# A change to a kernel

A Trainium2 kernel in raw Bass. Each change is traced through the code before it is run; then its result is given, and at the end why.

## The inputs

The reference program's inputs, by name, type and shape:

~~~text
L0_attn_x: float32 [4, 1024, 128]
L0_attn_W_qkv_v: float32 [32, 128]
L0_attn_W_qkv_u: float32 [384, 32]
L0_attn_W_o_v: float32 [32, 128]
L0_attn_W_o_u: float32 [128, 32]
L0_ffn_gate_w1: float32 [128, 128]
L0_ffn_gate_b1: float32 [128]
L0_ffn_gate_w2: float32 [8, 128]
L0_ffn_gate_b2: float32 [8]
L0_ffn_W1: float32 [512, 128]
L0_ffn_b1: float32 [512]
L0_ffn_W2: float32 [128, 512]
L0_ffn_b2: float32 [128]
L0_ffn_TW1: float32 [8, 512, 128]
L0_ffn_Tb1: float32 [8, 512]
L0_ffn_TW2: float32 [8, 128, 512]
L0_ffn_Tb2: float32 [8, 128]
L1_attn_Wq: float32 [128, 128]
L1_attn_Wk: float32 [128, 128]
L1_attn_Wv: float32 [128, 128]
L1_ffn_Wqkv: float32 [6, 128, 3072]
L1_ffn_q_scale: float32 [6, 64]
L1_ffn_k_scale: float32 [6, 64]
L1_ffn_Wo: float32 [6, 1024, 128]
L1_ffn_ln_g: float32 [6, 128]
L1_ffn_ln_b: float32 [6, 128]
L1_ffn_W1: float32 [6, 128, 682]
L1_ffn_b1: float32 [6, 682]
L1_ffn_W2: float32 [6, 341, 128]
L1_ffn_b2: float32 [6, 128]
~~~

## The kernel

This version passes the check below. Parts that the changes do not touch are left out, as marked.

~~~python
from contextlib import ExitStack
import concourse.bass as bass
import numpy as np
from concourse import mybir
F32 = mybir.dt.float32
BF16 = mybir.dt.bfloat16
ALU = mybir.AluOpType
ACT = mybir.ActivationFunctionType
AX_X = mybir.AxisListType.X
P = 128
BATCH, SEQ, DIM = 4, 1024, 128
TOKENS = BATCH * SEQ
# ... lines 13 to 16 left out
HEADS = 16
HD = DIM // HEADS
RANK = 32
FF, EXPERTS = 512, 8
DEPTH, DH, WIN = 6, 64, 32
INNER = HEADS * DH
# ... lines 23 to 32 left out
FIRST = 1
def ds(start, n):
    return bass.ds(start, n)
# ... lines 36 to 51 left out
    nc.tensor.matmul(stat[:, 1, :], ones[:, :], sq[:, :], start=True, stop=True).then_inc(ln["var"], 1)
# ... lines 53 to 65 left out
def build(nc, A, out_dram):
    with ExitStack() as whole:
        def keep(name, shape, dt=F32):
            return whole.enter_context(nc.sbuf_tensor(name, shape, dt))
        XT = keep("XT", [P, TOKENS])
        X0 = 0
        ident = keep("ident", [P, P])
        ones = keep("ones", [P, P])
        eps = keep("eps", [P, 1])
# ... lines 75 to 88 left out
        with ExitStack() as ctx:
            vals = ctx.enter_context(nc.sbuf_tensor("a1_vals", [P, TILES, HEADS, HD + 1], F32))
            attn = ctx.enter_context(nc.sbuf_tensor("a1_attn", [P, TILES, DIM], F32))
# ... lines 92 to 95 left out
        with ExitStack() as ctx:
            vals = ctx.enter_context(nc.sbuf_tensor("a2_vals", [P, TILES, HEADS, HD + 1], F32))
            attn = ctx.enter_context(nc.sbuf_tensor("a2_attn", [P, TILES, DIM], F32))
# ... lines 99 to 101 left out
        XS = keep("XS", [P, BATCH * (SEQ + 1)])
        windowed(nc, A, XT, ident, ones, eps, XS)
        last_norm(nc, XT, XS, ones, eps, out_dram)
def project(nc, A, tag, XT, X0, vals, q_parts, k_parts, low_rank):
    with ExitStack() as ctx:
        def sb(name, shape, dt=F32):
            return ctx.enter_context(nc.sbuf_tensor(f"{tag}p_{name}", shape, dt))
# ... lines 109 to 113 left out
        part = sb("part", [P, 2, 3, CH], BF16)
# ... lines 115 to 122 left out
        with nc.Block() as block:
            @block.sync
            def _(sp):
# ... lines 126 to 132 left out
                for c in range(CHUNKS):
                    b, col = c // 2, c % 2 * CH
# ... lines 135 to 191 left out
def attention(nc, A, tag, vals, attn, q_parts, k_parts, ident, causal):
    with ExitStack() as ctx:
        def sb(name, shape, dt=F32):
            return ctx.enter_context(nc.sbuf_tensor(f"{tag}_{name}", shape, dt))
# ... lines 196 to 229 left out
        v_ready, consts, cast, zeroed = sem("v_ready"), sem("consts", 0), sem("cast"), sem("zeroed")
# ... lines 231 to 438 left out
def finish(nc, A, tag, XT, X0, attn, ident, ones, eps, low_rank):
    with ExitStack() as ctx:
        def sb(name, shape, dt=F32):
            return ctx.enter_context(nc.sbuf_tensor(f"{tag}f_{name}", shape, dt))
# ... lines 443 to 503 left out
def expert_ffn(nc, A, XT, X0, ones, eps):
    WC = 2 * FF + FF // P + 1
    B1, B2 = 2 * FF, 2 * FF + FF // P
    with ExitStack() as ctx:
        def sb(name, shape, dt=F32):
            return ctx.enter_context(nc.sbuf_tensor(f"ffn_{name}", shape, dt))
# ... lines 510 to 518 left out
        hid = sb("hid", [P, CH])
# ... lines 520 to 522 left out
        gate = sb("gate", [P, EXPERTS])
# ... lines 524 to 535 left out
        with nc.Block() as block:
# ... lines 537 to 576 left out
            def _(act):
                act.wait_ge(weights, 96)
                with act.Fori(0, BATCH) as b:
# ... lines 580 to 585 left out
                    for half in range(2):
                        for f in range(4):
                            act.wait_ge(u_done, b * 8 + (half * 4 + f + 1) + FIRST)
                            act.wait_ge(y_done, b * 2 + half + FIRST)
                            nc.scalar.activation(u[:, f, :], p_u[:, f % 2, :], ACT.Gelu_apprx_tanh,
                                                 bias=merged[:, B1 + f:B1 + f + 1]).then_inc(u_kept, 1)
# ... lines 592 to 621 left out
def windowed(nc, A, XT, ident, ones, eps, XS):
    PAIR = 2 * P
    PPL = TOKENS // PAIR
    PPB = SEQ // PAIR
    PAIRS = DEPTH * PPL
# ... lines 627 to 629 left out
    with ExitStack() as ctx:
        def sb(name, shape, dt=F32):
            return ctx.enter_context(nc.sbuf_tensor(f"w_{name}", shape, dt))
        sem = semaphores(nc, ctx, "w")
        wk = sb("wk", [P, INNER])
        wq = sb("wq", [P, INNER])
        wv = sb("wv", [P, INNER])
        wo = sb("wo", [P, INNER // P, DIM])
# ... lines 638 to 643 stand in the diff
        tabk = sb("tabk", [P, 2, PAIR])
        notfirst = sb("notfirst", [P, PPB])
        center = sb("center", [P, P])
        headsum = sb("headsum", [P, 2, WIN])
        headcast = sb("headcast", [P, 8, P], BF16)
        maskb = sb("maskb", [P, PPB, CH], BF16)
        identb = sb("identb", [P, P], BF16)
        xg = sb("xg", [P, PAIR])
# ... lines 652 to 658 left out
        nrm = sb("nrm", [P, 4, HEADS])
# ... lines 660 to 666 left out
        rkb = sb("rkb", [P, PAIR], BF16)
# ... lines 668 to 672 left out
        probs = sb("probs", [P, 4, 2, QH, 2 * WIN])
        probsT = sb("probsT", [P, 4, 2, QH, 2, WIN])
# ... lines 675 to 681 stand in the diff
        rsh = sb("rsh", [P, PAIR])
        gl = sb("gl", [P, 3, PAIR])
        hid = sb("hid", [P, 3, PAIR])
        p_a = ctx.enter_context(nc.psum_tensor("w_pa", [P, 4, CH], F32))
        p_r = [ctx.enter_context(nc.psum_tensor(f"w_pr{j}", [P, 2, PAIR], F32)) for j in range(3)]
        p_c = ctx.enter_context(nc.psum_tensor("w_pc", [P, 2, PAIR], F32))
# ... lines 688 to 695 left out
        FFN = (("g", 0, 0, 0), ("g", 1, 0, 1), ("g", 2, 1, 0), ("a", 2, 1, 1), ("a", 0, 2, 0), ("a", 1, 2, 1))
        def s_of(g):
            return p_a[:, g, :].rearrange("p (t c j) -> p t c j", t=2, c=QH)
        def o_of(w):
# ... lines 700 to 709 stand in the diff
            *(f"{k}{j}" for k in ("rk", "kt") for j in range(4)),
            *(f"unit{u}" for u in range(8)), *(f"read{u}" for u in range(8)), *(f"sin{u}" for u in range(8)), *(f"sq{u}" for u in range(8)),
            *(f"add{u}" for u in range(8)), *(f"v{k}" for k in range(4)), *(f"vk{k}" for k in range(4)),
            *(f"{k}{g}" for k in ("mx", "nm", "ex", "den", "rden", "pn", "pt") for g in range(4)))})
        S["x2"] = sem("x2", FIRST + PPL)
        def col(m):
            return m % PPL * PAIR + m % PPL // PPB
        with nc.Block() as block:
            @block.sync
            def _(sp):
                sp.dma_start(rot[:, :, :], A["c_rot"]).then_inc(S["consts"], 16)
                sp.dma_start(ksum[:, :, :], A["c_wmask"]).then_inc(S["consts"], 16)
                sp.dma_start(qT[:, 0:4, :], A["c_headcast"]).then_inc(S["consts"], 16)
                sp.dma_start(headsum[:, :, :], A["c_headsum"]).then_inc(S["consts"], 16)
                for dst, name in ((notfirst, "c_notfirst"), (center, "c_center"), (scales, "w_scales")):
                    sp.dma_start(dst[:, :], A[name]).then_inc(S["consts"], 16)
                def load_k(l):
                    sp.dma_start(wk[:, :], A["w_k"][l]).then_inc(S["wk"], 16)
                def load_q(l):
                    sp.dma_start(wq[:, :], A["w_q"][l]).then_inc(S["wq"], 16)
                def load_v(l):
                    sp.dma_start(wv[:, :], A["w_v"][l]).then_inc(S["wv"], 16)
                def load_o(l):
                    sp.dma_start(wo[:, :, :], A["w_o"][l]).then_inc(S["wo"], 16)
                def load_1(l):
                    sp.dma_start(w1[:, :], A["w_1"][l]).then_inc(S["w1"], 16)
# ... lines 736 to 741 stand in the diff
                def shift_v(m):
                    sp.wait_ge(S["vk1"], m + 1 + FIRST)
                    sp.dma_start(Vp[WIN:P, 0, :], V[0:P - WIN, 0, :]).then_inc(S["vshift"], 16)
# ... lines 745 to 751 stand in the diff
                    carry_v(m0)
                    shift_v(m0)
# ... lines 754 to 769 stand in the diff
                        sp.wait_ge(S["unit7"], m0 + PPL + FIRST)
                        load_q(l + 1)
                    carry_v(m0 + PPL - 1)
                    shift_v(m0 + PPL - 1)
                    if l + 1 < DEPTH:
                        sp.wait_ge(S["v3"], m0 + PPL + FIRST)
                        load_v(l + 1)
            @block.gpsimd
            def _(pool):
# ... lines 779 to 785 stand in the diff
                    lo = m % PPB * PAIR
                    at = m // PPL * 4 + 2 * a
                    nc.gpsimd.tensor_tensor(
                        tab[:, :, :], rot[:, 2 * a:2 * a + 2, ds(lo, PAIR)],
                        scales[:, ds(at, 2)].unsqueeze(2).broadcast_to([P, 2, PAIR]), ALU.mult).then_inc(S[done], 1)
                def table_q(m):
                    pool.wait_ge(S["sin7"], m + FIRST)
                    pool.wait_ge(S["read7"], m + FIRST)
                    table(tabq, 0, m, "tabq")
                def table_k(m):
                    pool.wait_ge(S["sin3"], m + FIRST)
                    pool.wait_ge(S["read3"], m + FIRST)
                    table(tabk, 1, m, "tabk")
                def rotate(u, m):
# ... lines 800 to 809 left out
                    nc.gpsimd.tensor_tensor((ksum if u < 4 else qT)[:, b:b + 2, :], cosb[:, u % 4, :, :],
                                            sinb[:, u % 4, :, :], ALU.add).then_inc(S[f"add{u}"], 1)
                def copy_x(m):
                    pool.wait_ge(S["x2"], m + 1 + FIRST)
                    pool.wait_ge(S["v3"], m + FIRST)
                    nc.gpsimd.tensor_copy(xg[:, :], XS[:, ds(col(m), PAIR)]).then_inc(S["xg"], 1)
                def carry_k(m):
                    pool.wait_ge(S["scored"], m + FIRST)
                    nc.gpsimd.tensor_tensor(
                        kT[:, :, 0:WIN], kT[:, :, PAIR:PAIR + WIN],
                        notfirst[:, ds(m % PPB, 1)].unsqueeze(2).broadcast_to([P, 8, WIN]),
                        ALU.mult).then_inc(S["kcarry"], 1)
                def scale_probs(g, m):
                    pool.wait_ge(S[f"rden{g}"], m + 1 + FIRST)
# ... lines 824 to 830 stand in the diff
                            rotate(u, n)
                    if attend:
                        for g in ORDER:
                            scale_probs(g, n - 1)
                    if early:
                        table_q(n + 1)
                        copy_x(n + 1)
                        for u in range(4):
                            rotate(u, n + 1)
                        if more:
                            table_k(n + 2)
                table_k(0)
                table_q(0)
                pool.wait_ge(S["xs"], 4 + FIRST)
                copy_x(0)
# ... lines 846 to 858 stand in the diff
                    if u < 4:
                        w = wk
                        if u == 0:
                            pe.wait_ge(S["x2"], m + 1 + FIRST)
                            pe.wait_ge(S["wk"], m // PPL * 16 + 16)
                        pe.wait_ge(*((S[f"vk{u + 1}"], m + FIRST) if u < 3 else (S["sq0"], m + 1 + FIRST)))
                    else:
                        w = wq
                        if u == 4:
                            pe.wait_ge(S["wq"], m // PPL * 16 + 16)
# ... lines 869 to 874 left out
                def norms(m):
                    pe.wait_ge(S["sq7"], m + 1 + FIRST)
                    for a in (1, 0):
                        for j in range(2):
                            for c in range(QH):
                                u = 4 * (1 - a) + 2 * j + c // 2
                                mm = nc.tensor.matmul(N2_BANK[32 * c:32 * c + 32, a, :], headsum[:, j, :],
                                                      sq[:, u, c % 2, :], start=j == 0, stop=j == 1,
                                                      skip_group_check=True)
                    mm.then_inc(S["n2"], 1)
                def turn_norms(m):
                    pe.wait_ge(S["n2c"], m + 1 + FIRST)
                    pe.wait_ge(S["sq6"], m + 1 + FIRST)
                    for a in range(2):
                        for t in range(2):
# ... lines 890 to 899 stand in the diff
                                                 three[:, t, :, :].rearrange("p a h -> p (a h)"), ident[:, :])
                    mm.then_inc(S["kturned"], 1)
                def spread_norms(m, after_ffn):
                    pe.wait_ge(S["rkb"], m + 1 + FIRST)
                    for k in range(4):
# ... lines 905 to 911 stand in the diff
                            mm = nc.tensor.matmul(RK_BANK[k][:, j, :], headcast[:, 2 * k + j, :],
                                                  rkb[:, :], start=True, stop=True)
                        mm.then_inc(S[f"rk{k}"], 1)
                def project_v(m):
                    pe.wait_ge(S["xg"], m + 1 + FIRST)
                    pe.wait_ge(S["wv"], m // PPL * 16 + 16)
                    for k in range(4):
# ... lines 919 to 923 left out
                        nc.tensor.matmul(V_BANK[k][:, :, :].rearrange("p a b -> p (a b)"), xg[:, t * P:(t + 1) * P],
# ... lines 925 to 946 left out
                def values(m):
# ... lines 948 to 964 left out
                                                skip_group_check=True)
                    mm.then_inc(S["valued"], 1)
# ... lines 967 to 973 stand in the diff
                        mm = nc.tensor.matmul(p_c[:, 0, :], wo[:, p, :], oT[:, p, :, :].rearrange("p t q -> p (t q)"),
                                              start=p == 0, stop=p == HEADS // 2 - 1)
# ... lines 976 to 993 stand in the diff
                                pe.wait_ge(S[("gl01", "hid2", "hid")[bank]], m + FIRST)
# ... lines 995 to 1041 stand in the diff
                pe.wait_ge(S["cleared"], 1 + FIRST)
                pe.wait_ge(S["cast"], 1 + FIRST)
                pe.wait_ge(S["cast2"], 1 + FIRST)
# ... lines 1045 to 1058 stand in the diff
                def square(u, m):
                    act.wait_ge(S[f"read{u}"], m + 1 + FIRST)
                    if u == 0:
                        act.wait_ge(S["n2"], m + FIRST)
                    nc.scalar.square(sq[:, u, :, :], UNIT_BANK[u][:, :, :]).then_inc(S[f"sq{u}"], 1)
                def exps(g, t, m):
# ... lines 1065 to 1067 left out
                    for c in range(QH):
                        op = nc.scalar.activation(probs[:, g, t, c, :], s_of(g)[:, t, c, :], ACT.Exp,
                                                  bias=nm[:, g, t, c:c + 1],
# ... lines 1071 to 1073 left out
                def keep_norms(m):
                    act.wait_ge(S["n2"], m + 1 + FIRST)
                    act.wait_ge(S["nturned"], m + FIRST)
                    nc.scalar.copy(n2[:, :, :], N2_BANK[:, :, :]).then_inc(S["n2c"], 1)
                def norm_root(m):
                    act.wait_ge(S["nrm"], m + 1 + FIRST)
                    act.wait_ge(S["rn"], m + FIRST)
                    nc.scalar.activation(rn0[:, :, :], nrm[:, :, :], ACT.Ln).then_inc(S["lnn"], 1)
                    act.wait_ge(S["lnn"], m + 1 + FIRST)
                    nc.scalar.activation(rn0[:, :, :], rn0[:, :, :], ACT.Exp, scale=-0.5).then_inc(S["rn0"], 1)
                def square_x(m):
                    act.wait_ge(S["xc"], m + 1 + FIRST)
                    nc.scalar.square(xsq[:, :], xc[:, :]).then_inc(S["xsq"], 1)
# ... lines 1087 to 1093 stand in the diff
                    nc.scalar.preload_act_table(ACT.Gelu)
                    act.wait_ge(S["vecs"], m // PPL * 16 + 16)
                    act.wait_ge(S["hid"], m + FIRST)
                    for k in range(3):
                        act.wait_ge(S["f1" if k == 2 else "f0"], m + 1 + FIRST)
                        n = KCH[k][1] - KCH[k][0]
                        op = nc.scalar.activation(gl[0:n, k, :], F_BANK[k // 2][0:n, k % 2, :], ACT.Gelu,
                                                  bias=vecs[0:n, 7 + k:8 + k])
                        if k:
                            op.then_inc(S[("gl01", "gl")[k - 1]], 1)
                def keep_out(m):
                    act.wait_ge(S["valued"], m + 1 + FIRST)
# ... lines 1106 to 1109 left out
                def keep_v(m):
                    for k in range(4):
                        act.wait_ge(S[f"v{k}"], m + 1 + FIRST)
                        if k == 0:
                            act.wait_ge(S["valued"], m + FIRST)
                        if k == 2:
# ... lines 1116 to 1122 stand in the diff
                    if late:
                        square(4, n)
                    if attend:
                        exps(2, 0, n - 1)
                    if late:
                        square(5, n)
                    if attend:
                        exps(2, 1, n - 1)
                    if late:
                        square(6, n)
# ... lines 1133 to 1144 stand in the diff
                        norm_root(n)
# ... lines 1146 to 1153 stand in the diff
                        keep_v(n)
# ... lines 1155 to 1173 stand in the diff
                nc.vector.memset(XS[0:64, :].rearrange("p (b s) -> p b s", s=BCOLS)[:, :, SEQ:BCOLS], 0.0)
                for b in range(BATCH):
                    nc.vector.tensor_copy(XS[0:64, b * BCOLS:b * BCOLS + SEQ], XT[0:64, b * SEQ:(b + 1) * SEQ])
                    nc.vector.tensor_copy(XS[64:128, b * BCOLS + 1:(b + 1) * BCOLS],
                                          XT[64:128, b * SEQ:(b + 1) * SEQ]).then_inc(S["xs"], 1)
                nc.vector.tensor_copy(identb[:, :], ident[:, :]).then_inc(S["cast"], 1)
                dve.wait_ge(S["consts"], 7 * 16)
                nc.vector.tensor_copy(headcast[:, :, :].rearrange("p a f -> p (a f)"),
                                      qT[:, 0:4, :].rearrange("p a f -> p (a f)"))
                nc.vector.tensor_copy(maskb[:, :, :].rearrange("p a f -> p (a f)"),
                                      ksum[:, :, :].rearrange("p a f -> p (a f)")).then_inc(S["cast2"], 1)
                dve.wait_ge(S["cast2"], 1 + FIRST)
                dve.wait_ge(S["cleared"], 1 + FIRST)
# ... lines 1187 to 1196 left out
                def maximum(g, m):
# ... lines 1198 to 1204 left out
                    nc.vector.scalar_tensor_tensor(
                        nm[:, g, :, :].rearrange("p t c -> p (t c)"), mx[:, g, :], -1.0,
                        scale_of(g).rearrange("p t c -> p (t c)"), ALU.mult, ALU.mult).then_inc(S[f"nm{g}"], 1)
# ... lines 1208 to 1214 left out
                def turn_probs(g, m):
                    dve.wait_ge(S[f"pn{g}"], m + 1 + FIRST)
                    dve.wait_ge(S["valued"], m + FIRST)
# ... lines 1218 to 1241 stand in the diff
                    nc.vector.scalar_tensor_tensor(rsh[:, :], rsh[:, :], -0.5, rs0[:, :], ALU.mult,
                                                   ALU.mult).then_inc(S["rsh"], 1)
                    dve.wait_ge(S["xr"], m + 1 + FIRST)
                    dve.wait_ge(S["rsh"], m + 1 + FIRST)
# ... lines 1246 to 1252 stand in the diff
                    dve.wait_ge(S["rn0"], m + FIRST)
                    src = T_BANK[:, :, :].rearrange("p a (t c r) -> p (a t) c r", t=2, c=QH)[:, :, :, 0:4]
                    nc.vector.tensor_scalar(nrm[:, :, :].rearrange("p a (c r) -> p a c r", c=QH), src, 1e-24, None,
                                            ALU.max).then_inc(S["nrm"], 1)
                def norm_newton(m):
                    dve.wait_ge(S["rn0"], m + 1 + FIRST)
                    nc.vector.tensor_tensor(rnh[:, :, :], nrm[:, :, :], rn0[:, :, :], ALU.mult).then_inc(S["rna"], 1)
                    dve.wait_ge(S["rna"], m + 1 + FIRST)
                    nc.vector.scalar_tensor_tensor(rnh[:, :, :], rnh[:, :, :], -0.5, rn0[:, :, :], ALU.mult,
                                                   ALU.mult).then_inc(S["rnh"], 1)
                    dve.wait_ge(S["rnh"], m + 1 + FIRST)
                    nc.vector.scalar_tensor_tensor(rn[:, :, :], rnh[:, :, :], 1.5, rn0[:, :, :], ALU.add,
                                                   ALU.mult).then_inc(S["rn"], 1)
# ... lines 1266 to 1281 left out
                    nc.vector.tensor_copy(rkb[:, :], p_c[:, 0, :]).then_inc(S["rkb"], 1)
                def scale_k(m):
                    for k in range(4):
# ... lines 1285 to 1289 left out
                        nc.vector.tensor_tensor(kT[:, b, WIN:WIN + PAIR], ksum[:, b, :], RK_BANK[k][:, :, :],
                                                ALU.mult).then_inc(S[f"kt{k}"], 1)
# ... lines 1292 to 1295 left out
                def gate(m):
                    dve.wait_ge(S["out"], m + FIRST)
                    for k in (2, 0, 1):
                        dve.wait_ge(S["f2" if k < 2 else "f1"], m + 1 + FIRST)
                        dve.wait_ge(S["gl"], m + 1 + FIRST)
                        n = KCH[k][1] - KCH[k][0]
                        bank, at = (1, 1) if k == 2 else (2, k)
                        op = nc.vector.scalar_tensor_tensor(hid[0:n, k, :], F_BANK[bank][0:n, at, :],
# ... lines 1304 to 1336 stand in the diff
                    if late:
                        norm_newton(n)
                        split_norms(n)
                    if attend:
                        denominator(1, n - 1)
                        denominator(3, n - 1)
                    if late:
                        keep_scale(n)
                    if attend:
                        turn_probs(1, n - 1)
# ... lines 1347 to 1371 stand in the diff
            return ctx.enter_context(nc.sbuf_tensor(f"last_{name}", shape, dt))
        sem = semaphores(nc, ctx, "last")
        resid, sq, sd = sb("resid", [P, CH]), sb("sq", [P, CH]), sb("sd", [P, CH])
        stat = ctx.enter_context(nc.psum_tensor("last_stat", [P, 2, CH], F32))
        ln = {k: sem(f"ln_{k}") for k in ("resid", "mean", "sq", "var", "sd", "inv", "cent", "out")}
# ... lines 1377 to 1403 left out
def shape_constants():
# ... lines 1405 to 1410 left out
    before = np.where(c[None, :] < r[:, None], f32(-1e30), f32(0))
# ... lines 1412 to 1418 left out
    notfirst = np.ones((P, pairs), f32)
    notfirst[:, 0] = 0
    center = (ident - f32(1.0 / DIM)).astype(f32)
# ... lines 1422 to 1446 left out
def layout(i):
# ... lines 1448 to 1458 left out
    w2 = np.zeros((DEPTH, 3 * P, DIM), np.float32)
# ... lines 1460 to 1491 left out
def kernel(**inputs):
# ... lines 1493 to 1497 left out
    A = {k[3:]: nc.dram_tensor(k, v.shape, mybir.dt.from_np(v.dtype), kind="ExternalInput").ap()
# ... lines 1499 to 1503 left out
~~~

## The check

Each version is built for the chip and then run in the instruction-level simulator with its race detector on. The run must end, and the outputs must be finite and agree with the reference within bounds. A version can fail by a data race, a semaphore race, a deadlock, NaN or inf, wrong values, a read of memory that it has not written, or a refusal by the build. The simulator fills memory that was never written with NaN and refuses most reads of bytes that still belong to an earlier tile. The race detector takes semaphore waits and drains, with what follows from them, as order. Queue order serves between TensorE's matmuls and transposes, except in the row-tile case below; on another engine it does not order a compute instruction's write after an earlier compute instruction's read, whatever the distance. It also counts as data races, when nothing orders them, two engines on one PSUM bank and 32-partition quadrant, reads included; two matmuls from different row tiles of one tiling mode into one bank and quadrant; and two Pool instructions in which different Q7 cores both read or both write the same 16 partitions, the cores being counted from each operand's start partition. A wait on an engine's compute instruction covers its earlier compute instructions. Most reads of SBUF or PSUM bytes last written under another tensor's name are refused, padding included.

## Change 1, to the kernel above

~~~diff
--- before.py
+++ after.py
@@ -638,6 +638,7 @@
         w1 = sb("w1", [P, 2 * DI])
         w2 = sb("w2", [P, 3, DIM])
         vecs = sb("vecs", [P, 10])
+        vecn = sb("vecn", [P, 2])
         scales = sb("scales", [P, DEPTH * 4])
         rot = sb("rot", [P, 4, SEQ])
         tabq = sb("tabq", [P, 2, PAIR])
@@ -675,7 +676,7 @@
         V = sb("V", [P, 2, INNER])
         Vp = sb("Vp", [P, 2, INNER])
         oT = sb("oT", [P, HEADS // 2, 2, P])
-        x1 = sb("x1", [P, PAIR + 1])
+        xo = sb("xo", [P, PAIR])
         xc = sb("xc", [P, PAIR])
         xsq = sb("xsq", [P, PAIR])
         rs0 = sb("rs0", [P, PAIR])
@@ -700,10 +701,10 @@
             return p_a[:, w, :].rearrange("p (b t q) -> p b t q", b=HEADS // 2, t=2)
         def scale_of(g):
             return rqs[:, :, :, g % 2 * 2 + g // 2]
-        LOADS = ("consts", "wk", "wq", "wv", "wo", "w1", "w2", "vecs", "vcarry", "vshift")
+        LOADS = ("consts", "wk", "wq", "wv", "wo", "w1", "w2", "vecs", "vecn", "vcarry", "vshift")
         S = {k: sem(k, 0) for k in LOADS}
         S.update({k: sem(k) for k in (
-            "cleared", "cast", "cast2", "xs", "tabq", "tabk", "xg", "kcarry", "scored", "valued", "y", "x1p", "x1",
+            "cleared", "cast", "cast2", "xs", "tabq", "tabk", "xg", "kcarry", "scored", "valued", "y", "x1",
             "cx", "xc", "xsq", "var", "lnv", "rs0", "rsv", "rsh", "xr", "xn1", "xn", "f0", "f1", "f2", "gl01",
             "gl", "hid2", "hid", "out", "rqs", "ok", "n2", "n2c", "nturned", "nrm", "lnn", "rn0", "rna", "rnh",
             "rn", "hi", "rest", "mid", "three", "kturned", "rkb",
@@ -736,6 +737,8 @@
                 def load_2(l):
                     sp.dma_start(w2[:, :, :], A["w_2"][l]).then_inc(S["w2"], 16)
                     sp.dma_start(vecs[:, :], A["w_vecs"][l]).then_inc(S["vecs"], 16)
+                def load_n(l):
+                    sp.dma_start(vecn[:, :], A["w_vecs"][l][:, 0:2]).then_inc(S["vecn"], 16)
                 def carry_v(m):
                     sp.wait_ge(S["valued"], m + FIRST)
                     sp.dma_start(Vp[0:WIN, 0, :], V[P - WIN:P, 1, :]).then_inc(S["vcarry"], 16)
@@ -745,7 +748,7 @@
                     sp.dma_start(Vp[0:WIN, 1, :], V[P - WIN:P, 0, :]).then_inc(S["vshift"], 16)
                     sp.wait_ge(S["vk3"], m + 1 + FIRST)
                     sp.dma_start(Vp[WIN:P, 1, :], V[0:P - WIN, 1, :]).then_inc(S["vshift"], 16)
-                load_k(0), load_q(0), load_v(0), load_o(0), load_1(0), load_2(0)
+                load_k(0), load_q(0), load_v(0), load_o(0), load_1(0), load_2(0), load_n(0)
                 sp.wait_ge(S["cleared"], 1 + FIRST)
                 for l in range(DEPTH):
                     m0 = l * PPL
@@ -754,16 +757,21 @@
                     if l:
                         sp.wait_ge(S["y"], m0 + FIRST)
                         load_o(l)
-                        sp.wait_ge(S["f2"], m0 + FIRST)
-                        load_1(l)
                     carry_v(m0 + 1)
                     shift_v(m0 + 1)
                     if l:
+                        sp.wait_ge(S["xn"], m0 + FIRST)
+                        load_n(l)
+                        sp.wait_ge(S["f2"], m0 + FIRST)
+                        load_1(l)
+                    carry_v(m0 + 2)
+                    shift_v(m0 + 2)
+                    if l:
                         sp.wait_ge(S["x2"], m0 + PPL + FIRST)
                         load_2(l)
-                    with sp.Fori(0, PPL - 3) as i:
-                        carry_v(i + (m0 + 2))
-                        shift_v(i + (m0 + 2))
+                    with sp.Fori(0, PPL - 4) as i:
+                        carry_v(i + (m0 + 3))
+                        shift_v(i + (m0 + 3))
                     if l + 1 < DEPTH:
                         sp.wait_ge(S["unit3"], m0 + PPL + FIRST)
                         load_k(l + 1)
@@ -779,7 +787,6 @@
                 for tile in (V, Vp):
                     nc.gpsimd.memset(tile[:, :, :], 0.0)
                 nc.gpsimd.memset(three[:, :, :, :], 0.0)
-                nc.gpsimd.memset(x1[:, :], 0.0)
                 nc.gpsimd.memset(kT[:, :, :], 0.0).then_inc(S["cleared"], 1)
                 pool.wait_ge(S["consts"], 7 * 16)
                 def table(tab, a, m, done):
@@ -824,7 +831,7 @@
                     p = probs[:, g, :, :, :].rearrange("p t c j -> p (t c) j")
                     nc.gpsimd.tensor_tensor(p, p, rden[:, g, :].unsqueeze(2).broadcast_to([P, 2 * QH, 2 * WIN]),
                                             ALU.mult).then_inc(S[f"pn{g}"], 1)
-                def turn(n, attend, finish, late, early, more=True):
+                def turn(n, attend, late, early, more=True):
                     if late:
                         carry_k(n)
                         for u in range(4, 8):
@@ -846,13 +853,14 @@
                 for u in range(4):
                     rotate(u, 0)
                 table_k(1)
-                turn(0, False, False, True, True)
-                turn(1, True, False, True, True)
-                with nc.Fori(0, PAIRS - 4, engines=bass.OrderedEngineSet([pool.engine]), hint_back_edge=True) as i:
-                    turn(i + 2, True, True, True, True)
-                turn(PAIRS - 2, True, True, True, True, more=False)
-                turn(PAIRS - 1, True, True, True, False)
-                turn(PAIRS, True, True, False, False)
+                turn(0, False, True, True)
+                turn(1, True, True, True)
+                turn(2, True, True, True)
+                with nc.Fori(0, PAIRS - 5, engines=bass.OrderedEngineSet([pool.engine]), hint_back_edge=True) as i:
+                    turn(i + 3, True, True, True)
+                turn(PAIRS - 2, True, True, True, more=False)
+                turn(PAIRS - 1, True, True, False)
+                turn(PAIRS, True, False, False)
             @block.tensor
             def _(pe):
                 def unit(u, m):
@@ -890,10 +898,10 @@
                             mm = nc.tensor.transpose(T_BANK[:, a, t * P:(t + 1) * P], n2[:, a, t * P:(t + 1) * P],
                                                      ident[:, :])
                     mm.then_inc(S["nturned"], 1)
-                def turn_back(m, after_ffn):
+                def turn_back(m, mixing):
                     pe.wait_ge(S["three"], m + 1 + FIRST)
-                    if after_ffn:
-                        pe.wait_ge(S["rsv"], m - 1 + FIRST)
+                    if mixing:
+                        pe.wait_ge(S["x1"], m - 1 + FIRST)
                     pe.wait_ge(S["rkb"], m + FIRST)
                     for t in range(2):
                         mm = nc.tensor.transpose(p_c[:, 0, t * P:(t + 1) * P],
@@ -905,7 +913,7 @@
                         if k == 3:
                             pe.wait_ge(S["kt0"], m + 1 + FIRST)
                         elif after_ffn:
-                            pe.wait_ge(S[("gl01", "hid2", "hid")[k]], m - 1 + FIRST)
+                            pe.wait_ge(S[("gl01", "hid2", "hid")[k]], m - 2 + FIRST)
                         else:
                             pe.wait_ge(S[("sq7", "n2c", "nrm")[k]], m + 1 + FIRST)
                         for j in range(2):
@@ -967,7 +975,7 @@
                 def mix(m, has_next):
                     pe.wait_ge(S["wo"], m // PPL * 16 + 16)
                     pe.wait_ge(S["ok"], m + 1 + FIRST)
-                    pe.wait_ge(S["x2"], m + PPL + FIRST)
+                    pe.wait_ge(S["x1"], m + FIRST)
                     if has_next:
                         pe.wait_ge(S["rkb"], m + 2 + FIRST)
                     for p in range(HEADS // 2):
@@ -976,18 +984,18 @@
                     mm.then_inc(S["y"], 1)
                 def centre(m):
                     pe.wait_ge(S["x1"], m + 1 + FIRST)
-                    nc.tensor.matmul(p_c[:, 1, :], center[:, :], x1[:, 0:PAIR], start=True,
+                    nc.tensor.matmul(p_c[:, 1, :], center[:, :], XS[:, ds(col(m), PAIR)], start=True,
                                      stop=True).then_inc(S["cx"], 1)
                 def variance(m):
                     pe.wait_ge(S["xsq"], m + 1 + FIRST)
-                    nc.tensor.matmul(p_c[:, 0, :], ones[:, :], xsq[:, :], start=True, stop=True).then_inc(S["var"], 1)
+                    nc.tensor.matmul(p_c[:, 1, :], ones[:, :], xsq[:, :], start=True, stop=True).then_inc(S["var"], 1)
                 def ffn_in(m, late, attend):
                     pe.wait_ge(S["w1"], m // PPL * 16 + 16)
                     pe.wait_ge(S["xn"], m + 1 + FIRST)
                     for what, k, bank, at in FFN:
                         if at == 0:
                             if late:
-                                pe.wait_ge(S[("sq7", "n2c", "nrm")[bank]], m + 3 + FIRST)
+                                pe.wait_ge(S[("sq7", "n2c", "nrm")[bank]], m + 4 + FIRST)
                             elif attend:
                                 pe.wait_ge(S[("vk2", "vk3", "vk1")[bank]], PAIRS + FIRST)
                             else:
@@ -995,47 +1003,46 @@
                         lo, hi = KCH[k]
                         off = DI if what == "g" else 0
                         mm = nc.tensor.matmul(F_BANK[bank][0:hi - lo, at, :], w1[:, off + lo:off + hi],
-                                              xc[:, :], start=True, stop=True)
+                                              xo[:, :], start=True, stop=True)
                         if at == 1:
                             mm.then_inc(S[f"f{bank}"], 1)
-                def ffn_out(m, late):
+                def ffn_out(m, mixing):
                     pe.wait_ge(S["w2"], m // PPL * 16 + 16)
                     pe.wait_ge(S["hid"], m + 1 + FIRST)
-                    if late:
-                        pe.wait_ge(S["rkb"], m + 3 + FIRST)
+                    if mixing:
+                        pe.wait_ge(S["rsv"], m + 2 + FIRST)
                     for k, (lo, hi) in enumerate(KCH):
                         mm = nc.tensor.matmul(p_c[:, 1, :], w2[0:hi - lo, k, :], hid[0:hi - lo, k, :],
                                               start=k == 0, stop=k == 2)
                     mm.then_inc(S["out"], 1)
-                def turn(n, attend, finish, late, early):
+                def turn(n, attend, mixing, feed, late, early):
                     if attend:
                         scores(n - 1)
                     if late:
                         for u in (4, 5, 6):
                             unit(u, n)
-                    if finish:
+                    if mixing:
                         mix(n - 2, attend)
                     if late:
                         unit(7, n)
-                    if finish:
+                        norms(n)
+                    if mixing:
                         centre(n - 2)
                     if late:
-                        norms(n)
-                    if finish:
+                        turn_norms(n)
+                    if feed:
+                        ffn_in(n - 3, late, attend)
+                    if mixing:
                         variance(n - 2)
                     if late:
-                        turn_norms(n)
-                    if finish:
-                        ffn_in(n - 2, late, attend)
-                    if late:
-                        turn_back(n, finish)
+                        turn_back(n, mixing)
                     if attend:
                         values(n - 1)
                     if late:
-                        spread_norms(n, finish)
+                        spread_norms(n, feed)
                         project_v(n)
-                    if finish:
-                        ffn_out(n - 2, late)
+                    if feed:
+                        ffn_out(n - 3, mixing)
                     if early:
                         for u in range(4):
                             unit(u, n + 1)
@@ -1045,14 +1052,16 @@
                 pe.wait_ge(S["xs"], 4 + FIRST)
                 for u in range(4):
                     unit(u, 0)
-                turn(0, False, False, True, True)
-                turn(1, True, False, True, True)
-                with nc.Fori(0, PAIRS - 4, engines=bass.OrderedEngineSet([pe.engine]), hint_back_edge=True) as i:
-                    turn(i + 2, True, True, True, True)
-                turn(PAIRS - 2, True, True, True, True)
-                turn(PAIRS - 1, True, True, True, False)
-                turn(PAIRS, True, True, False, False)
-                turn(PAIRS + 1, False, True, False, False)
+                turn(0, False, False, False, True, True)
+                turn(1, True, False, False, True, True)
+                turn(2, True, True, False, True, True)
+                with nc.Fori(0, PAIRS - 5, engines=bass.OrderedEngineSet([pe.engine]), hint_back_edge=True) as i:
+                    turn(i + 3, True, True, True, True, True)
+                turn(PAIRS - 2, True, True, True, True, True)
+                turn(PAIRS - 1, True, True, True, True, False)
+                turn(PAIRS, True, True, True, False, False)
+                turn(PAIRS + 1, False, True, True, False, False)
+                turn(PAIRS + 2, False, False, True, False, False)
             @block.scalar
             def _(act):
                 nc.scalar.preload_act_table_set("natural_log_exp_and_others")
@@ -1087,7 +1096,7 @@
                 def var_root(m):
                     act.wait_ge(S["var"], m + 1 + FIRST)
                     act.wait_ge(S["xn1"], m + FIRST)
-                    nc.scalar.activation(rs0[:, :], p_c[:, 0, :], ACT.Ln, bias=eps[:, 0:1]).then_inc(S["lnv"], 1)
+                    nc.scalar.activation(rs0[:, :], p_c[:, 1, :], ACT.Ln, bias=eps[:, 0:1]).then_inc(S["lnv"], 1)
                     act.wait_ge(S["lnv"], m + 1 + FIRST)
                     nc.scalar.activation(rs0[:, :], rs0[:, :], ACT.Exp, scale=-0.5).then_inc(S["rs0"], 1)
                 def gelu(m):
@@ -1116,7 +1125,7 @@
                             act.wait_ge(S["vcarry"], m * 16 + 16)
                         nc.scalar.copy(V[:, k // 2, k % 2 * CH:(k % 2 + 1) * CH],
                                        V_BANK[k][:, :, :].rearrange("p a b -> p (a b)")).then_inc(S[f"vk{k}"], 1)
-                def turn(n, attend, finish, late, early):
+                def turn(n, attend, mixing, feed, late, early):
                     if attend:
                         exps(0, 0, n - 1)
                         exps(0, 1, n - 1)
@@ -1133,12 +1142,10 @@
                         square(7, n)
                     if attend:
                         exps(1, 0, n - 1)
-                    if finish:
+                    if late:
+                        keep_norms(n)
+                    if mixing:
                         square_x(n - 2)
-                    if late:
-                        keep_norms(n)
-                    if finish:
-                        var_root(n - 2)
                     if attend:
                         exps(1, 1, n - 1)
                     if late:
@@ -1146,8 +1153,10 @@
                     if attend:
                         exps(3, 0, n - 1)
                         exps(3, 1, n - 1)
-                    if finish:
-                        gelu(n - 2)
+                    if mixing:
+                        var_root(n - 2)
+                    if feed:
+                        gelu(n - 3)
                     if attend:
                         keep_out(n - 1)
                     if late:
@@ -1155,19 +1164,21 @@
                     if early:
                         for u in range(4):
                             square(u, n + 1)
-                    if finish:
+                    if feed:
                         nc.scalar.preload_act_table_set("natural_log_exp_and_others")
                 act.wait_ge(S["cleared"], 1 + FIRST)
                 for u in range(4):
                     square(u, 0)
-                turn(0, False, False, True, True)
-                turn(1, True, False, True, True)
-                with nc.Fori(0, PAIRS - 4, engines=bass.OrderedEngineSet([act.engine]), hint_back_edge=True) as i:
-                    turn(i + 2, True, True, True, True)
-                turn(PAIRS - 2, True, True, True, True)
-                turn(PAIRS - 1, True, True, True, False)
-                turn(PAIRS, True, True, False, False)
-                turn(PAIRS + 1, False, True, False, False)
+                turn(0, False, False, False, True, True)
+                turn(1, True, False, False, True, True)
+                turn(2, True, True, False, True, True)
+                with nc.Fori(0, PAIRS - 5, engines=bass.OrderedEngineSet([act.engine]), hint_back_edge=True) as i:
+                    turn(i + 3, True, True, True, True, True)
+                turn(PAIRS - 2, True, True, True, True, True)
+                turn(PAIRS - 1, True, True, True, True, False)
+                turn(PAIRS, True, True, True, False, False)
+                turn(PAIRS + 1, False, True, True, False, False)
+                turn(PAIRS + 2, False, False, True, False, False)
             @block.vector
             def _(dve):
                 nc.vector.memset(XS[64:128, :].rearrange("p (b s) -> p b s", s=BCOLS)[:, :, 0:1], 0.0)
@@ -1218,24 +1229,18 @@
                     nc.vector.transpose(probsT[:, g, :, :, :, :].rearrange("p t c k q -> p (t c k q)"),
                                         probs[:, g, :, :, :].rearrange("p t c j -> p (t c j)")).then_inc(S[f"pt{g}"], 1)
                 def residual(m):
-                    dve.wait_ge(S["x2"], m + PPL + FIRST)
-                    nc.vector.tensor_tensor(x1[64:128, 0:1], x1[64:128, PAIR:PAIR + 1],
-                                            notfirst[64:128, ds(m % PPB, 1)], ALU.mult).then_inc(S["x1p"], 1)
-                    dve.wait_ge(S["x1p"], m + 1 + FIRST)
                     dve.wait_ge(S["y"], m + 1 + FIRST)
                     c = col(m)
-                    nc.vector.tensor_tensor(x1[0:64, 0:PAIR], XS[0:64, ds(c, PAIR)], p_c[0:64, 0, :], ALU.add)
-                    nc.vector.tensor_tensor(x1[64:128, 1:PAIR + 1], XS[64:128, ds(c + 1, PAIR)], p_c[64:128, 0, :],
-                                            ALU.add).then_inc(S["x1"], 1)
+                    nc.vector.tensor_tensor(XS[0:64, ds(c, PAIR)], XS[0:64, ds(c, PAIR)], p_c[0:64, 0, :], ALU.add)
+                    nc.vector.tensor_tensor(XS[64:128, ds(c + 1, PAIR)], XS[64:128, ds(c + 1, PAIR)],
+                                            p_c[64:128, 0, :], ALU.add).then_inc(S["x1"], 1)
                 def keep_centred(m):
                     dve.wait_ge(S["cx"], m + 1 + FIRST)
-                    dve.wait_ge(S["f2"], m + FIRST)
                     nc.vector.tensor_copy(xc[:, :], p_c[:, 1, :]).then_inc(S["xc"], 1)
                 def layer_norm(m):
-                    dve.wait_ge(S["vecs"], m // PPL * 16 + 16)
                     dve.wait_ge(S["xsq"], m + 1 + FIRST)
                     dve.wait_ge(S["rs0"], m + 1 + FIRST)
-                    nc.vector.scalar_tensor_tensor(rsh[:, :], p_c[:, 0, :], eps[:, 0:1], rs0[:, :], ALU.add,
+                    nc.vector.scalar_tensor_tensor(rsh[:, :], p_c[:, 1, :], eps[:, 0:1], rs0[:, :], ALU.add,
                                                    ALU.mult).then_inc(S["rsv"], 1)
                     nc.vector.tensor_tensor(xc[:, :], xc[:, :], rs0[:, :], ALU.mult).then_inc(S["xr"], 1)
                     dve.wait_ge(S["rsv"], m + 1 + FIRST)
@@ -1246,7 +1251,9 @@
                     nc.vector.scalar_tensor_tensor(xc[:, :], rsh[:, :], 1.5, xc[:, :], ALU.add,
                                                    ALU.mult).then_inc(S["xn1"], 1)
                     dve.wait_ge(S["xn1"], m + 1 + FIRST)
-                    nc.vector.tensor_scalar(xc[:, :], xc[:, :], vecs[:, 0:1], vecs[:, 1:2], ALU.mult,
+                    dve.wait_ge(S["f2"], m + FIRST)
+                    dve.wait_ge(S["vecn"], m // PPL * 16 + 16)
+                    nc.vector.tensor_scalar(xo[:, :], xc[:, :], vecn[:, 0:1], vecn[:, 1:2], ALU.mult,
                                             ALU.add).then_inc(S["xn"], 1)
                 def norm_floor(m):
                     dve.wait_ge(S["nturned"], m + 1 + FIRST)
@@ -1304,33 +1311,34 @@
                                                             vecs[0:n, 4 + k:5 + k], gl[0:n, k, :], ALU.add, ALU.mult)
                         if k:
                             op.then_inc(S["hid2" if k == 2 else "hid"], 1)
-                def second_residual(m):
+                def second_residual(m, mixing):
                     dve.wait_ge(S["out"], m + 1 + FIRST)
+                    if mixing:
+                        dve.wait_ge(S["cx"], m + 2 + FIRST)
                     c = col(m)
                     nc.vector.scalar_tensor_tensor(XS[0:64, ds(c, PAIR)], p_c[0:64, 1, :], vecs[0:64, 2:3],
-                                                   x1[0:64, 0:PAIR], ALU.add, ALU.add)
+                                                   XS[0:64, ds(c, PAIR)], ALU.add, ALU.add)
                     nc.vector.scalar_tensor_tensor(XS[64:128, ds(c + 1, PAIR)], p_c[64:128, 1, :], vecs[64:128, 2:3],
-                                                   x1[64:128, 1:PAIR + 1], ALU.add, ALU.add).then_inc(S["x2"], 1)
-                def turn(n, attend, finish, late, early):
+                                                   XS[64:128, ds(c + 1, PAIR)], ALU.add,
+                                                   ALU.add).then_inc(S["x2"], 1)
+                def turn(n, attend, mixing, feed, late, early):
                     if attend:
                         for g in ORDER:
                             maximum(g, n - 1)
                     if late:
                         for u in (4, 5, 6):
                             products(u, n)
-                    if finish:
+                    if mixing:
                         residual(n - 2)
                     if late:
                         products(7, n)
-                    if finish:
-                        keep_centred(n - 2)
                     if attend:
                         denominator(0, n - 1)
                         denominator(2, n - 1)
+                    if mixing:
+                        keep_centred(n - 2)
                     if late:
                         norm_floor(n)
-                    if finish:
-                        layer_norm(n - 2)
                     if attend:
                         turn_probs(0, n - 1)
                         turn_probs(2, n - 1)
@@ -1347,25 +1355,29 @@
                         turn_probs(3, n - 1)
                     if late:
                         keep_parts(n)
-                    if finish:
-                        gate(n - 2)
+                    if mixing:
+                        layer_norm(n - 2)
+                    if feed:
+                        gate(n - 3)
                     if late:
                         scale_k(n)
-                    if finish:
-                        second_residual(n - 2)
+                    if feed:
+                        second_residual(n - 3, mixing)
                     if early:
                         for u in range(4):
                             products(u, n + 1)
                 for u in range(4):
                     products(u, 0)
-                turn(0, False, False, True, True)
-                turn(1, True, False, True, True)
-                with nc.Fori(0, PAIRS - 4, engines=bass.OrderedEngineSet([dve.engine]), hint_back_edge=True) as i:
-                    turn(i + 2, True, True, True, True)
-                turn(PAIRS - 2, True, True, True, True)
-                turn(PAIRS - 1, True, True, True, False)
-                turn(PAIRS, True, True, False, False)
-                turn(PAIRS + 1, False, True, False, False)
+                turn(0, False, False, False, True, True)
+                turn(1, True, False, False, True, True)
+                turn(2, True, True, False, True, True)
+                with nc.Fori(0, PAIRS - 5, engines=bass.OrderedEngineSet([dve.engine]), hint_back_edge=True) as i:
+                    turn(i + 3, True, True, True, True, True)
+                turn(PAIRS - 2, True, True, True, True, True)
+                turn(PAIRS - 1, True, True, True, True, False)
+                turn(PAIRS, True, True, True, False, False)
+                turn(PAIRS + 1, False, True, True, False, False)
+                turn(PAIRS + 2, False, False, True, False, False)
 def last_norm(nc, XT, XS, ones, eps, out_dram):
     with ExitStack() as ctx:
         def sb(name, shape, dt=F32):
~~~

### Trace

1. Hunks, in diff order.
   - New SBUF `vecn` [P,2]. `x1` goes, and `xo` [P,PAIR] arrives.
   - Semaphore `vecn` is added and `x1p` removed. `load_n` is added, and the sync queue reorders `load_1`, `load_n`, `load_2`.
   - The Pool memset of `x1` goes. Pool peels turn 2.
   - PE: `turn_back` waits `x1` in place of `rsv`. `spread_norms` shifts to m-2. `mix` waits `x1` in place of `x2`. `centre` reads `XS`. `variance` writes `p_c[:, 1, :]` in place of `p_c[:, 0, :]`. `ffn_in` reads `xo` and lags three turns. `ffn_out` waits `rsv`.
   - ACT: `var_root` reads `p_c[:, 1, :]` and moves after `exps(3, 1, ...)`.
   - DVE: `residual` works in place on `XS`. `keep_centred` drops `f2`. `layer_norm` moves after `keep_parts`. `second_residual` gains a `cx` wait.

2. Space: `xo` is 1024 B against 1028 B for `x1`, and `vecn` adds 8 B. Growth is a few bytes.

3. Sync queue. The first passes per layer are m0, m0+1, m0+2, then `sp.Fori(0, PPL - 4)` gives m0+3 to m0+14, and the closing pair is m0+15, so 16 in all. Can `load_1(l)` stall the queue in a cycle? It waits for `f2` of m0-1, which PE issues in turn m0+2. `keep_v(m0+2)` needs `carry_v(m0+2)`, and that comes later in the same turn. `ffn_in(m0-1)` needs `xn(m0-1)` from turn m0+1, so there is no cycle. `load_n(l)` waits `xn` of m0-1, also from turn m0+1, and `layer_norm(m0)` runs in turn m0+2.

4. In-place `XS`. Does `residual(n-2)` overwrite columns that attention still reads? It writes upper columns up to col(n-2)+256, which is the first upper column of pair n-1. `unit(u, n-1)` finished on PE before `mix(n-2)`, and `residual` waits `y`. `copy_x(n-1)` is followed by `project_v(n-1)`, which waits `xg` on PE in turn n-1. Both reads precede `y`.

5. `centre(n-2)` needs the boundary column at its first-residual value. `second_residual(n-3)` would change it, but `dve.wait_ge(S["cx"], m + 2 + FIRST)` with m=n-3 means `centre(n-2)` is done. At batch starts, col(4)=1025, and the upper half there is a zero pad that pair 3 (columns 769 to 1024) does not touch.

6. `xo` is written in `layer_norm(m)` after `f2 >= m + FIRST`, that is after `ffn_in(m-1)`, and read after `xn`. `xc` now has only ACT and DVE users. ACT's `square_x` read of it is covered by the `xsq` wait in `layer_norm`.

7. PSUM layout. `p_a` takes 4 banks and `p_r` takes 3, each of its tensors 2×256×4 = 2048 B. `p_c` is [P,2,256] fp32, again 2048 B. So `p_c[:, 0, :]` and `p_c[:, 1, :]` lie in the same bank on all four quadrants. The Trainium skill's PSUM page says that two engines on one bank and quadrant collide even at disjoint columns, and that read against read collides too. Every pair of users of `p_c` on different engines therefore needs an order.

8. Users in turn n, PE order: `mix(n-2)`, `centre(n-2)`, `variance(n-2)` (half 1), `turn_back(n)` (half 0), `ffn_out(n-3)` (half 1). Readers: DVE `residual`, `keep_centred`, the `rkb` copy, `layer_norm`, `second_residual`; ACT `var_root`.

9. `centre` after `residual`: it waits `x1 >= m+1+FIRST`. `variance` after `keep_centred`: it waits `xsq`, and `square_x` waits `xc`. Both are ordered.

10. Does `turn_back(n)` write while `var_root(n-2)` reads? Take turn 2, the first with mixing. PE issues `variance(0)`, then `turn_back(2, True)`. The latter waits `three >= 3+FIRST`, `x1 >= 1+FIRST` (that is `residual(0)`) and `rkb >= 2+FIRST` (pair 1). The old `rsv` wait, which covered `layer_norm(0)` and so the `rs0` read of ACT, is gone.
    - `var_root(0)` waits `var >= 1+FIRST` and `xn1 >= 0+FIRST`, then reads `p_c[:, 1, :]` with Ln.

11. Could `three` cover it indirectly? `three(2)` follows from the `norm_newton`/`split_norms` chain, which needs `rn0(2)` from `norm_root(2)`. ACT issues `norm_root(n)`, then `exps(3, 0)`, `exps(3, 1)`, then `var_root(n-2)`. A wait on `rn0` covers only earlier ACT work, and `var_root` is later.
    - Some lines of `split_norms`, `keep_scale` and `keep_parts` are left out. DVE's printed order puts `layer_norm(n-2)`, the consumer of `rs0`, after `keep_parts(n)`.
    - In the other direction, `var_root` waits only `var` and `xn1`. `var` comes from the PE instruction before `turn_back`, and `xn1` from the previous pair. Neither follows the transposes.

12. So in turn 2 the transposes of `turn_back(2)` into `p_c[:, 0, :]` and the Ln of `var_root(0)` on `p_c[:, 1, :]` touch one bank with nothing between them. The same turn puts the DVE copy `tensor_copy(rkb[:, :], p_c[:, 0, :])` beside that Ln, two reads of one bank by two engines. Its order against ACT depends on nothing printed. Every later turn up to PAIRS-1 repeats the pair.

13. `layer_norm(n-2)` on DVE reads `p_c[:, 1, :]` too. Against `turn_back(n)` it would be safe if the `rkb` copy, which follows `kturned`, precedes it. That does not help the ACT read.

14. `ffn_out(n-3)` waits `rsv >= n-1+FIRST`, so `layer_norm(n-2)` has read and, through `rs0`, so has `var_root`.

15. `mix` lost its `x2` wait. In turn PAIRS+1, `mix(PAIRS-1)` waits `wo`, `ok`, and `x1` of `residual(PAIRS-2)`. None of these printed waits covers `second_residual(PAIRS-3)`, which reads `p_c[:, 1, :]` at the end of DVE's turn PAIRS. PE has just issued `ffn_out(PAIRS-3)` before this `mix`. Unless the hidden lines of `keep_out` wait on `x2`, this is a second unordered pair.
    - In middle turns `unit(3, n)` waits `sq0`, and `square` waits `read0`. If DVE's `products` posts that (its lines are left out), the previous `second_residual` is covered. The tail has no such unit.

16. Deadlock check. `layer_norm(n-2)` needs `f2` of `ffn_in(n-3)`, issued earlier on PE in the same turn, and `rs0` from ACT. `gate` needs `gl`, which ACT issues after `var_root`. `ffn_out` waits `rsv`, which DVE issues before `gate`. No cycle appears.

17. Forecast. The in-place `XS`, the loads and the lagged FFN hold. The shared `p_c` bank is met first, in turn 2: PE's `turn_back` against ACT's `var_root`, with the covering `rsv` wait removed. The tail `mix` fault is met later. The detector should report a PSUM bank conflict, a data race.

Verdict before the run: it fails with a data race (chance of passing: 4 in 100).

### Result

The version failed with a data race.

~~~text
PsumBankConflict: PSUM bank conflict (core 0): PE WRITE(w_pc) and the earlier Activation READ(w_pc) both use PSUM bank 7, partitions 0-31, and nothing orders them: the earlier instruction is Activation instruction #1221 and engine PE is only synchronized with Activation instructions through #1212.
Prior Instruction I-10748 : ACT Activation wait:S[w_xn1]>=1 out=[dt.float32@w_rs0_set:[[256, 128], [1, 256]]] in=[dt.float32@w_pc_set+256:[[512, 128], [1, 256]], dt.float32@eps_set:[[1, 128], [1, 1]], 1, 0] func=ActivationFunctionType.Ln  update:S[w_lnv]++1
Current Instruction I-8166 :  PE Matmult wait:S[w_rkb]>=3 out=[dt.float32@w_pc_set:[[512, 128], [1, 128]]] in=[dt.float32@ident_set:[[128, 128], [1, 128]], dt.float32@w_three_set:[[256, 128], [1, 128]]] start_tensor_calc=True stop_tensor_calc=True is_transpose=True tile_size=(128, 128) tile_position=(0, 0) 
~~~

## Trying a fix

Steps 10 and 12 found it: I-10748 is `var_root(0)`'s Ln (`w_xn1>=1`); I-8166 is turn 2's transpose (`w_rkb>=3`). PE is synchronized through #1212, the Ln is #1221. A repair must place the Ln after the transposes and the `rkb` copy. Step 15's `mix` needs `x2` too, with `rsv` for turn 3.

~~~diff
--- before.py
+++ after.py
@@ -976,5 +976,6 @@
                     pe.wait_ge(S["wo"], m // PPL * 16 + 16)
                     pe.wait_ge(S["ok"], m + 1 + FIRST)
-                    pe.wait_ge(S["x1"], m + FIRST)
+                    pe.wait_ge(S["rsv"], m + FIRST)
+                    pe.wait_ge(S["x2"], m - 1 + PPL + FIRST)
                     if has_next:
                         pe.wait_ge(S["rkb"], m + 2 + FIRST)
@@ -1094,5 +1095,7 @@
                     act.wait_ge(S["xc"], m + 1 + FIRST)
                     nc.scalar.square(xsq[:, :], xc[:, :]).then_inc(S["xsq"], 1)
-                def var_root(m):
+                def var_root(m, late):
+                    if late:
+                        act.wait_ge(S["rkb"], m + 3 + FIRST)
                     act.wait_ge(S["var"], m + 1 + FIRST)
                     act.wait_ge(S["xn1"], m + FIRST)
@@ -1155,5 +1158,5 @@
                         exps(3, 1, n - 1)
                     if mixing:
-                        var_root(n - 2)
+                        var_root(n - 2, late)
                     if feed:
                         gelu(n - 3)
~~~

`var_root(n - 2)` now follows `rkb` of pair n, so both the transposes and the DVE copy precede its read; `ffn_out` already waits for `rsv`. In `mix`, `rsv` and `x2` cover the previous turn's readers, the tail included. Both posts come from the previous turn, and `rkb` likely needs only ACT work issued before `var_root`, so no cycle is expected. The risk is a hidden wait or another fault in the long change. Chance of passing: 84 in 100.

The patched version passed the check.

The run confirms the patch as a whole; it was not run on a chip. It cures the reported fault: in late turns `var_root` runs after the transposes and the `rkb` copy, so ACT's Ln and the `gelu` behind it can no longer overlap them. The two `mix` waits were not tested alone. "`rsv` for turn 3" is unproven as a need: `sq0` likely covers it through left-out `products` lines. "A repair must place the Ln after the transposes" is too strict. By the printed waits the other direction would order the bank too: `turn_back` could wait for `lnv` of `var_root(m - 2)`, and the `rkb` copy, which follows the transposes, would then follow the Ln. That version was not run.

## Why change 1 failed

Any two engines that touch one PSUM bank and quadrant need an order, reads included, whichever half each uses. The rule is the check's. The Trainium skill's PSUM page agrees that disjoint columns still collide, so a chip would be harmed whenever the accesses overlap. Before the change, `turn_back` waited for `rsv`, which `layer_norm` posts only after waiting for `rs0`, and so after the Ln.

The trace in hindsight. Steps 7, 10, 11 and 12 decided it, and they hold. Nine ACT instructions separate the two numbers in the message: eight of `exps(3, ...)`, then the Ln. That fits step 11's order.

Step 15's doubt, `mix` without `x2`, was never run to a report. The patched version guards it with `m - 1 + PPL + FIRST`, the value of `x2` after `second_residual(m - 2)`, which is pair PAIRS-3 for the last `mix`. By the printed waits turn PAIRS has the same gap: `mix(PAIRS-2)` against `second_residual(PAIRS-4)`. The new wait covers that too.

Step 12's read pair, the `rkb` copy beside the Ln, is not named by the message; the patched version orders it as well. Steps 11 and 13 rest partly on left-out lines.

To carry over. When a wait on a PSUM bank is replaced because the data moved to the bank's other half, list every access that another engine still makes to either half, and check that each pair on a common quadrant is ordered, in one direction or the other.
